# A change to a kernel

A Trainium2 kernel in raw Bass. Each change is traced through the code before it is run; then its result is given, and at the end why.

## The inputs

From the reference program:

~~~python
kernel_name = 'mk_gnn_resnorm_d4_gnn_r16_d8a6ab'
~~~

The reference program's inputs, by name, type and shape:

~~~text
x: float32 [6250, 128]
src: int32 [206250]
dst: int32 [206250]
edge_attr_50: float32 [206250, 50]
edge_type_16: int32 [206250]
edge_weight: float32 [206250]
node_type_8: int32 [6250]
L0_gnn_W: float32 [128, 128]
L0_gnn_att_src: float32 [4, 32]
L0_gnn_att_dst: float32 [4, 32]
L0_gnn_gat_bias: float32 [128]
L0_gnn_skip_W: float32 [128, 128]
L0_gnn_skip_b: float32 [128]
L0_gnn_ln_g: float32 [128]
L0_gnn_ln_b: float32 [128]
L1_gnn_Wlin: float32 [128, 128]
L1_gnn_blin: float32 [128]
L1_gnn_gamma: float32 [128]
L1_gnn_beta: float32 [128]
L1_gnn_Wg: float32 [128, 128]
L1_gnn_bg: float32 [128]
L2_gnn_type_emb: float32 [8, 128]
L2_gnn_Wk: float32 [256, 128]
L2_gnn_Wq: float32 [256, 128]
L2_gnn_Wv: float32 [256, 128]
L2_gnn_rel_scale: float32 [16, 8]
L2_gnn_Wo: float32 [128, 128]
L2_gnn_bo: float32 [128]
L2_gnn_Wskip: float32 [256, 128]
L2_gnn_gamma: float32 [128]
L2_gnn_beta: float32 [128]
L3_gnn_mlp_w1: float32 [128, 50]
L3_gnn_mlp_b1: float32 [128]
L3_gnn_mlp_w2: float32 [128, 128]
L3_gnn_mlp_b2: float32 [128]
L3_gnn_lin1_w: float32 [128, 128]
L3_gnn_lin2_w: float32 [128, 128]
L3_gnn_lin2_b: float32 [128]
L3_gnn_lin_w: float32 [128, 128]
L3_gnn_lin_b: float32 [128]
~~~

## The kernel

This version passes the check below. Parts that the changes do not touch are left out, as marked.

~~~python
from contextlib import ExitStack
import numpy as np
import concourse.bass as bass
from concourse import mybir
F32 = mybir.dt.float32
BF16 = mybir.dt.bfloat16
I32 = mybir.dt.int32
U32 = mybir.dt.uint32
ALU = mybir.AluOpType
ACT = mybir.ActivationFunctionType
AX = mybir.AxisListType
P = 128
N = 6250
E = 206250
KT = 4
SLOTS = 4
ROUND = KT * SLOTS
NR = -(-E // (P * ROUND))
T = NR * ROUND
# ... lines 20 to 25 left out
CN = CT * P
NC = -(-(N + P) // CN)
NP = NC * CN
NT = NP // P
HALF = ROUND // 2
RW = ROUND * P
PAIRS = NR // 2
RELQ = -(-NR // 4)
DEEP = 2 * SLOTS
H0, C0 = 4, 32
H2, C2 = 8, 16
# ... lines 37 to 42 left out
GW = P + Z0
KVW = 2 * P + H2
NTYPE, NREL, NG = 8, 16, 50
PIECES = 3
TY = 64 + NTYPE
BIG = 1e30
# ... lines 49 to 55 stand in the diff
    def mark(self, ins):
        ins.then_inc(self.sem, 1)
        self.n += 1
    def settle(self):
        self.engine.wait_ge(self.sem, self.base + self.n)
    def link(self, ins):
        self.mark(ins)
        self.settle()
class Arena:
    def __init__(self, tensor, lo, hi):
        self.t, self.at, self.hi = tensor, lo, hi
# ... lines 67 to 82 left out
def build(nc, a, out):
    ctx = ExitStack()
    with ctx:
# ... lines 86 to 88 left out
        def sem(name):
            layer_sems.append(nc.alloc_semaphore(name=name))
            return layer_sems[-1]
        passed = {e: nc.alloc_semaphore(name=f"passed_{e}") for e in ("sync", "gpsimd", "scalar", "vector", "tensor")}
        def met(engine, i=None):
            if isinstance(i, int):
                return
            name = {nc.sync: "sync", nc.gpsimd: "gpsimd", nc.scalar: "scalar", nc.vector: "vector", nc.tensor: "tensor"}[engine]
            engine.sem_inc(passed[name], 1)
# ... lines 98 to 101 left out
        def sems(name, n=SLOTS):
            return [sem(f"{name}{b}") for b in range(n)]
# ... lines 104 to 108 left out
        kv_d = scratch("hgt_kv_table", (NP, 2 * P))
        q_d = scratch("hgt_q_table", (NP, P))
        tab3_d = scratch("schnet_table", (NP, P))
        rel_d = scratch("relation_rows", (P, (T + ROUND) * H2))
        brk_d = scratch("segment_breaks", (2, TP * P * P))
        tbrk_d = scratch("tile_breaks", (2, TP * P))
        xT = sb("xT", [P, NP])
        xn = sb("xn", [P, NT, P])
        AC = sb("AC", [P, T * 2 * H0])
        PM = sb("PM", [P, T * H2])
        TMP = sb("TMP", [P, TW])
# ... lines 120 to 123 left out
        iota_f = sb("iota_f", [P, P])
        iota_p = sb("iota_p", [P, 1])
        ident = sb("ident", [P, P])
        ones = sb("ones", [P, P])
        padneg = sb("padneg", [P, ROUND])
        asd = sb("asd", [P, NT, 2 * H0])
        dinv = sb("dinv", [P, NT])
# ... lines 131 to 133 left out
        WB = sb("WB", [P, 5 * P])
        rows = sb("rows", [P, 3 * P])
# ... lines 136 to 142 left out
        PS = [ctx.enter_context(nc.psum_tensor(f"ps{i}", [P, 2, 512], F32)) for i in range(4)]
# ... lines 144 to 152 left out
        acc1 = AC[:, 0:NP]
        hkeep = AC[:, NP:2 * NP].rearrange("p (t f) -> p t f", f=P)
        def table_rows(d, c, width):
            return d[bass.ds(c * CN, CN), 0:width].rearrange("(t p) f -> p t f", p=P)
        def row_bc(name, n=P, parts=P):
            return a[name].partition_broadcast(parts)
# ... lines 159 to 166 left out
        A = Arena(TMP, 0, TW)
# ... lines 168 to 175 left out
        prev_i = A.take(TP * P, dtype=I32)
        next_i = A.take(TP * P, dtype=I32)
        rows_l = A.take(TP, P)
# ... lines 179 to 185 stand in the diff
        ip = A.take(1, dtype=I32)
        by_att = A.take(P)
        starts, stops = prev_i.bitcast(F32), next_i.bitcast(F32)
        A = Arena(AC, 0, T * 2 * H0)
        h_rows = A.take(NT, TAB0)
        piece, rest = A.take(NT, H0), A.take(NT, H0)
# ... lines 192 to 199 left out
        with nc.Block() as block:
# ... lines 201 to 250 left out
            def _(act):
# ... lines 252 to 257 left out
                for n in range(GROUPS):
                    tiles = slice(n * GROUP, n * GROUP + len(group_tiles(n)))
                    products = group_bank(n)[:, 0:len(group_tiles(n)) * ROW0].rearrange("p (t f) -> p t f", f=ROW0)
# ... lines 261 to 275 left out
            def _(dve):
# ... lines 277 to 284 left out
                s.mark(dve.tensor_copy(iota_f[:, :], iw))
                s.mark(dve.tensor_copy(iota_p[:, :], ip))
# ... lines 287 to 292 stand in the diff
                first_t, first_n, last_t, last_b, first_r = (marks[:, j, :] for j in range(5))
# ... lines 294 to 303 left out
                for hi in STORED:
                    left = asd[:, lo:hi, H0:2 * H0]
                    dve.wait_ge(evac, 2 * -(-hi // GROUP))
                    for j in range(PIECES):
                        kept = h_rows[:, lo:hi, P + H0:TAB0].bitcast(BF16)[:, :, j * H0:(j + 1) * H0]
                        sp_.link(dve.tensor_copy(kept, left))
                        if j < PIECES - 1:
                            sp_.link(dve.tensor_copy(piece[:, lo:hi, :], kept))
                            sp_.link(dve.tensor_tensor(rest[:, lo:hi, :], left, piece[:, lo:hi, :], ALU.subtract))
                            left = rest[:, lo:hi, :]
# ... lines 314 to 347 left out
        def newton(dve, s, r, v, w):
            s.link(dve.tensor_tensor(w, r, r, ALU.mult))
            s.link(dve.tensor_tensor(w, w, v, ALU.mult))
            s.link(dve.tensor_scalar(w, w, -0.5, 1.5, ALU.mult, ALU.add))
            s.link(dve.tensor_tensor(r, r, w, ALU.mult))
        def rstd_act(act, ln_done, vr, rs, var_ready, rstd_ready, count, extra=0):
# ... lines 354 to 357 left out
        def either(engine, program):
            narrow = engine.value_load(narrow_i[0:1, 0:1], min_val=0, max_val=1)
            with engine.If(narrow > 0):
                program(True)
            with engine.Else():
                program(False)
        def first_node(engine, tile):
            return engine.value_load(first_i[0:1, bass.ds(tile, 1)], min_val=0, max_val=N)
# ... lines 366 to 392 left out
        def onehot(dve, dst, n):
# ... lines 394 to 399 stand in the diff
        ohT_done, oh_done, msg_done, agg, acc_step = (sem("gat_dst_onehot"), sem("gat_onehot"), sem("gat_messages"), sem("gat_sums"), sem("gat_added"))
# ... lines 401 to 404 left out
        A = Arena(PM, T, T * H2)
# ... lines 406 to 413 left out
        A = Arena(TMP, 0, TW)
        by_node = A.take(2, GW)
# ... lines 416 to 742 left out
        ld, staged, mm, read, used, fs, acts, vrdy, rrdy, lnd, xt, xc = (sem("gat_end_loads"), sem("gat_end_staged"), sem("gat_end_products"),
            sem("gat_end_read"), sem("gat_end_used"), sem("gat_end_dve"), sem("gat_end_exp"), sem("gat_end_var"), sem("gat_end_rstd"),
            sem("gat_end_ln"), sem("gat_end_x_t"), sem("gat_end_x_copied"))
        A = Arena(PM, 0, T * H2)
# ... lines 747 to 768 left out
        def keep_x(act, c, banks, xt, xc):
            for j in range(PARTS):
                act.wait_ge(xt, PARTS * c + j + 1)
                met(act)
                nc.scalar.copy(xT[:, bass.ds(c * CN + j * PN, PN)], psv(banks[j], PN)).then_inc(xc, 1)
        with nc.Block() as block:
            @block.sync
            def _(sp):
                for j, n_ in enumerate(("L0_gnn_gat_bias", "L0_gnn_skip_b", "L0_gnn_ln_g", "L0_gnn_ln_b")):
                    sp.dma_start(rb[:, j, :], row_bc(n_)).then_inc(ld, 16)
                sp.wait_ge(ld, 64)
# ... lines 780 to 866 left out
        ld, staged, mm, lin, bs, bact, used, stored, row_free = (sem("gcn_loads"), sem("gcn_staged"), sem("gcn_products"), sem("gcn_linear"),
            sem("gcn_dve"), sem("gcn_act"), sem("gcn_used"), sem("gcn_stored"), sem("gcn_row_free"))
        A = Arena(TMP, 0, TW)
        ys = A.take(CN)
        hrow = A.take(CT, P)
        A = Arena(PM, 0, T * H2)
        x1 = A.take(NP)
        sq = A.take(N)
        with nc.Block() as block:
# ... lines 876 to 927 left out
            def _(dve):
# ... lines 929 to 944 left out
                with dve.Fori(0, NC) as c:
# ... lines 946 to 951 left out
                    dve.tensor_copy(hkeep[:, bass.ds(c * CT, CT), :], hrow).then_inc(used, 1)
        gath, oh_done, agg, acc_step = sems("gcn_gathered", DEEP), sem("gcn_onehot"), sem("gcn_sums"), sem("gcn_added")
        ty_ready, ty_done, rel_mm, rel_kept, rel_stored = (sem("gcn_edge_types"), sem("gcn_type_onehot"), sem("gcn_rel_product"), sem("gcn_rel_kept"),
                                                           sems("gcn_rel_stored", 2))
        rel_ld, rel_done = sem("gcn_rel_loads"), sem("gcn_rel_pieces")
# ... lines 957 to 977 stand in the diff
        with nc.Block() as block:
            @block.sync
            def _(sp):
                def load_types(i):
                    sp.dma_start(types, a["rel_row"][0, i * RW:(i + 1) * RW].partition_broadcast(KINDS)).then_inc(ty_ready, 16)
# ... lines 983 to 988 stand in the diff
                sp.dma_start(WB[:, 4 * P:5 * P], a["L2_gnn_Wo"]).then_inc(hp_ld, 16)
                sp.dma_start(emb_T, a["L2_gnn_type_emb_T"]).then_inc(hp_ld, 16)
                sp.dma_start(out_bias, a["L2_gnn_bo"].partition_broadcast(NTYPE)).then_inc(hp_ld, 16)
                sp.wait_ge(hp, 4)
                for j in range(3):
                    sp.dma_start(tyrow[32 * j:32 * j + NTYPE, :], a["type_row"][0].partition_broadcast(NTYPE)).then_inc(tr_ld, 16)
# ... lines 995 to 1000 stand in the diff
                    if n >= DEEP:
                        pool.wait_ge(agg, n - DEEP + 1 + SLOTS)
                    for k in range(KT):
                        pool.indirect_dma_start(out=g[n % DEEP][:, k, :], out_offset=None, in_=tab1_d,
                                                in_offset=bass.IndirectOffsetOnAxis(ap=src_idx[:, n * KT + k:n * KT + k + 1], axis=0)).then_inc(gath[n % DEEP], 16)
            @block.tensor
            def _(pe):
                pe.sem_inc(agg, SLOTS)
# ... lines 1009 to 1015 stand in the diff
                        for t in range(ROUND):
                            m = nc.tensor.matmul(rel_ps[par][:, t, :], oh16[:, par, t * P:(t + 1) * P], relb, start=True, stop=True)
                        m.then_inc(rel_mm, 1)
# ... lines 1019 to 1021 left out
                        for b in range(SLOTS):
# ... lines 1023 to 1025 left out
                            for k in range(KT):
# ... lines 1027 to 1029 left out
                                else:
# ... lines 1031 to 1050 stand in the diff
            @block.vector
            def _(dve):
                def edge_onehot(i, par):
                    dve.tensor_tensor(oh[:, par, :, :], iota_ps.unsqueeze(1).to_broadcast([P, ROUND, P]),
                                      over(lr[:, bass.ds(i * ROUND, ROUND)], P, ROUND, P), ALU.is_equal).then_inc(oh_done, 1)
# ... lines 1056 to 1058 left out
                def program(narrow):
                    def round_(j, i, par, last):
                        if not last:
                            dve.wait_ge(rel_mm, i + 1)
                            edge_types(i + 1, 1 - par)
# ... lines 1064 to 1080 stand in the diff
                        s.link(dve.tensor_scalar(above[:, j:j + 1], iota_p[0:KINDS, :], float((j + 1) * NREL), -1.0, ALU.is_ge, ALU.mult))
                    s.link(dve.scalar_tensor_tensor(kind, above[:, 0:1], float(NREL), iota_p[0:KINDS, :], ALU.mult, ALU.add))
                    s.mark(dve.scalar_tensor_tensor(rel_iota, above[:, 1:2], float(NREL), kind, ALU.mult, ALU.add))
# ... lines 1084 to 1090 left out
                def type_rows():
# ... lines 1092 to 1098 left out
                    for j in range(3):
                        part_ = T8b[32 * j:32 * j + NTYPE, :]
                        s.link(dve.tensor_copy(part_, t8))
                        if j < 2:
                            s.link(dve.tensor_copy(t8b, part_))
# ... lines 1104 to 1109 stand in the diff
                dve.sem_inc(hp, 1)
                dve.wait_ge(hp, 4)
                dve.memset(acc1, 0.0).then_inc(acc_step, 1)
                dve.tensor_copy(iota_ps, iota_f[:, :]).then_inc(acc_step, 1)
                dve.wait_ge(acc_step, 2)
                dve.sem_inc(acc_step, 6)
                rel_pieces()
# ... lines 1117 to 1317 stand in the diff
        ohT_done, oh_done, msg_done, agg, acc_step, scored = (sem("hgt_dst_onehot"), sem("hgt_onehot"), sem("hgt_messages"), sem("hgt_sums"), sem("hgt_added"),
# ... lines 1319 to 1329 left out
        A = Arena(PM, 0, T * H2)
# ... lines 1331 to 1333 left out
        A = Arena(TMP, 0, TW)
# ... lines 1335 to 1337 left out
        by_node = A.take(2, KVW - P)
        relw = A.take(2, 4, ROUND, H2)
# ... lines 1340 to 1631 left out
        var_ready, rstd_ln, rstd_ready = [[sem(f"hgt_end_{k}{j}") for j in range(2)] for k in ("var", "rstd_ln", "rstd")]
        y_ready, elu_ln, elu_ready, scaled, normed = (sem("hgt_end_y"), sem("hgt_end_relu"), sem("hgt_end_exp"), sem("hgt_end_scaled"), sem("hgt_end_x"))
        x_t, x_copied, row_mm, row_copied, stored = (sem("hgt_end_x_t"), sem("hgt_end_x_copied"), sem("sch_products"), sem("sch_copied"), sem("sch_stored"))
        bt, fs, cd, cs = sem("sch_bias"), sem("hgt_end_dve"), sem("sch_cutoff"), sem("sch_sin")
        A = Arena(TMP, 0, TW)
# ... lines 1637 to 1639 left out
        st = A.take(NT, 6)
# ... lines 1641 to 1647 left out
        reference = ref_b[:, (NR - 1) % 2, 0:1]
# ... lines 1649 to 1658 stand in the diff
                sp.dma_start(cw, a["w_et"]).then_inc(w_ld, 16)
                for n in range(GROUPS4):
                    sp.wait_ge(row_copied, n + 1)
                    sp.dma_start(tab3_d[columns_of(n), :].rearrange("(t p) f -> p t f", p=P), y[:, nodes_of(n), :]).then_inc(stored, 16)
                sp.wait_ge(stored, 16 * GROUPS4)
# ... lines 1664 to 1675 left out
            def _(pe):
                for k in range(4):
                    at, ps = sums_t(k)
# ... lines 1679 to 1698 left out
                def turn_x(n):
                    pe.wait_ge(normed, tiles_of(n)[-1] + 1)
                    if n >= 2:
                        pe.wait_ge(x_copied, n - 1)
                    for k, t_ in enumerate(tiles_of(n)):
                        m = nc.tensor.transpose(group_ps(n % 2, n)[:, k, :], xn[:, t_, :], ident[:, :])
                    m.then_inc(x_t, 1)
# ... lines 1706 to 1731 left out
                def rstds(j, k):
                    at = span_of(BATCHES[j])
                    act.wait_ge(var_ready[k], j + 1)
                    nc.scalar.activation(w["rstd"][:, at], w["var"][:, at], ACT.Ln).then_inc(rstd_ln[k], 1)
                    act.wait_ge(rstd_ln[k], j + 1)
                    nc.scalar.activation(w["rstd"][:, at], w["rstd"][:, at], ACT.Exp, scale=-0.5).then_inc(rstd_ready[k], 1)
                def exps(j):
                    for n in range(*BATCHES[j]):
                        act.wait_ge(y_ready, n + 1)
                        nc.scalar.activation(t[:, nodes_of(n), :], y[:, nodes_of(n), :], ACT.Relu, scale=-1.0).then_inc(elu_ln, 1)
                    for n in range(*BATCHES[j]):
                        act.wait_ge(elu_ln, n + 1)
                        nc.scalar.activation(t[:, nodes_of(n), :], t[:, nodes_of(n), :], ACT.Exp, scale=-1.0).then_inc(elu_ready, 1)
                def norm(j):
                    act.wait_ge(scaled, j + 1)
                    for t_ in tiles_in(BATCHES[j]):
                        nc.scalar.activation(xn[:, t_, :], t[:, t_, :], ACT.Identity, scale=w["rstd"][:, t_:t_ + 1], bias=w["shift"][:, t_:t_ + 1]).then_inc(normed, 1)
                def keep_x(n):
                    act.wait_ge(x_t, n + 1)
                    nc.scalar.copy(skip[:, nodes_of(n), :], group_ps(n % 2, n)).then_inc(x_copied, 1)
# ... lines 1752 to 1754 left out
                def finish(lo, hi):
                    keep_x(lo)
                    for n in range(lo, hi):
                        if n + 1 < hi:
                            keep_x(n + 1)
                        keep_rows(n)
# ... lines 1761 to 1830 left out
                    s.link(dve.tensor_scalar(w["shift"][:, at], w["mean2"][:, at], 0.5, None, ALU.mult))
                    for t_ in tiles_in(BATCHES[j]):
                        s.mark(dve.scalar_tensor_tensor(y[:, t_, :], t[:, t_, :], w["shift"][:, t_:t_ + 1], gamma, ALU.subtract, ALU.mult))
# ... lines 1834 to 1836 left out
                            m = dve.scalar_tensor_tensor(y[:, t_, :], y[:, t_, :], w["rstd"][:, t_:t_ + 1], beta, ALU.mult, ALU.add)
# ... lines 1838 to 1855 left out
                def scales(j):
                    dve.wait_ge(rstd_ready[1], j + 1)
                    scale_and_shift(dve, s, w, span_of(BATCHES[j]))
                    dve.sem_inc(scaled, 1)
# ... lines 1860 to 1889 left out
        z_mm, sp_act, sp_done, w_mm, msg_done, oh_done, agg, acc_step, softs = (sem("sch_z"), sem("sch_log"), sem("sch_softplus"), sem("sch_filters"),
            sem("sch_messages"), sem("sch_onehot"), sem("sch_sums"), sem("sch_added"), sem("sch_act"))
        A = Arena(PM, 0, T * H2)
# ... lines 1893 to 1897 left out
        A = Arena(TMP, after_cw, TW)
# ... lines 1899 to 1905 left out
            def _(sp):
                def load_attr(i):
                    sp.dma_start(attr[:, i % 2, :], a["attrT"][:, i * RW:(i + 1) * RW]).then_inc(attr_ready[i % 2], 16)
                for i in range(2):
                    load_attr(i)
                for i in range(NR - 2):
                    sp.wait_ge(z_mm, (i + 1) * SLOTS)
                    load_attr(i + 2)
# ... lines 1914 to 2012 left out
        ld, mm, used, fs, acts, vrdy, rrdy, lnd, z_act, st = (sem("sch_end_loads"), sem("sch_end_products"), sem("sch_end_used"), sem("sch_end_dve"),
            sem("sch_end_soft"), sem("sch_end_var"), sem("sch_end_rstd"), sem("sch_end_ln"), sem("sch_end_log"), sem("sch_end_stored"))
        A = Arena(TMP, 0, TW)
# ... lines 2016 to 2023 left out
            def _(sp):
                sp.dma_start(lb, row_bc("L3_gnn_lin_b")).then_inc(ld, 16)
                with sp.Fori(0, NC) as c:
                    sp.wait_ge(used, c + 1)
                    met(sp)
                    sp.dma_start(table_rows(out, c, P), xn[:, bass.ds(c * CT, CT), :]).then_inc(st, 16)
                sp.wait_ge(st, 16 * NC)
# ... lines 2031 to 2080 left out
    def edges(v, fill, shift=0):
# ... lines 2082 to 2118 left out
~~~

## The check

Each version is built for the chip and then run in the instruction-level simulator with its race detector on. The run must end, and the outputs must be finite and agree with the reference within bounds. A version can fail by a data race, a semaphore race, a deadlock, NaN or inf, wrong values, a read of memory that it has not written, or a refusal by the build. The simulator fills memory that was never written with NaN and refuses most reads of bytes that still belong to an earlier tile. The race detector takes semaphore waits and drains, with what follows from them, as order. Queue order serves between TensorE's matmuls and transposes, except in the row-tile case below; on another engine it does not order a compute instruction's write after an earlier compute instruction's read, whatever the distance. It also counts as data races, when nothing orders them, two engines on one PSUM bank and 32-partition quadrant, reads included; two matmuls from different row tiles of one tiling mode into one bank and quadrant; and two Pool instructions in which different Q7 cores both read or both write the same 16 partitions, the cores being counted from each operand's start partition. A wait on an engine's compute instruction covers its earlier compute instructions. Most reads of SBUF or PSUM bytes last written under another tensor's name are refused, padding included.

## Change 1, to the kernel above

~~~diff
--- before.py
+++ after.py
@@ -49,7 +49,8 @@
 LN_EPS, BN_EPS, SM_EPS = 1e-5, 1e-5, 1e-16
 LN2 = float(np.log(2.0))
 SP_CAP = 20.0
-TW = 5658
+TW = 5660
+PACE, LAG = 62, 60
 class Steps:
     def __init__(self, engine, sem, base=0):
         self.engine, self.sem, self.base, self.n = engine, sem, base, 0
@@ -179,7 +180,7 @@
         marks = A.take(5, TP, dtype=I32)
         bounds = A.take(2 * NR, dtype=I32)
         span = A.take(NR)
-        nar, away = A.take(1), A.take(1)
+        nar, away, ahead = A.take(1), A.take(1), A.take(1)
         base = A.take(TP)
         any_brk = A.take(2, TP)
         iw = A.take(P, dtype=I32)
@@ -287,6 +288,9 @@
                 s.link(dve.tensor_tensor(span, bounds[:, NR:2 * NR], bounds[:, 0:NR], ALU.subtract))
                 s.link(dve.tensor_reduce(nar, span, AX.X, ALU.max))
                 s.link(dve.tensor_scalar(nar, nar, float(P), None, ALU.is_lt))
+                s.link(dve.scalar_tensor_tensor(span, iota_f[:, 0:NR], -float(PACE), bounds[:, 0:NR], ALU.mult, ALU.add))
+                s.link(dve.tensor_reduce(ahead, span, AX.X, ALU.min))
+                s.link(dve.scalar_tensor_tensor(nar, ahead, -float(LAG), nar, ALU.is_ge, ALU.mult))
                 s.mark(dve.tensor_copy(narrow_i[:, :], nar[0:1, :]))
                 s.mark(dve.tensor_scalar(away, nar, -1.0, None, ALU.mult))
                 dve.wait_ge(ld_marks, 16)
@@ -394,6 +398,42 @@
             return dve.tensor_tensor(
                 dst, iota_f[:, :].unsqueeze(1).to_broadcast([P, KT, P]),
                 over(lr[:, bass.ds(n * KT, KT)], P, KT, P), ALU.is_equal)
+        GROUPS4 = -(-NT // KT)
+        BATCHES = ((0, 4), (4, 8), (8, GROUPS4))
+        def tiles_of(n):
+            return range(n * KT, min((n + 1) * KT, NT))
+        def tiles_in(batch):
+            return range(batch[0] * KT, min(batch[1] * KT, NT))
+        def span_of(batch):
+            return slice(batch[0] * KT, min(batch[1] * KT, NT))
+        def group_ps(bank, n):
+            return PS[bank // 2][:, bank % 2, 0:len(tiles_of(n)) * P].rearrange("p (k f) -> p k f", f=P)
+        def variance(dve, s, st, w, at):
+            me, mo = st[:, at, 1], st[:, at, 4]
+            s.mark(dve.tensor_tensor(w["diff"][:, at], me, mo, ALU.subtract))
+            s.mark(dve.scalar_tensor_tensor(w["var"][:, at], st[:, at, 2], P * LN_EPS, st[:, at, 5], ALU.add, ALU.add))
+            s.mark(dve.tensor_tensor(w["mean2"][:, at], me, mo, ALU.add))
+            s.settle()
+            s.link(dve.scalar_tensor_tensor(w["diff"][:, at], w["diff"][:, at], 0.25, w["diff"][:, at], ALU.mult, ALU.mult))
+            s.link(dve.scalar_tensor_tensor(w["var"][:, at], w["var"][:, at], 1.0 / P, w["diff"][:, at], ALU.mult, ALU.add))
+        def scale_and_shift(dve, s, w, at):
+            newton(dve, s, w["rstd"][:, at], w["var"][:, at], w["diff"][:, at])
+            s.link(dve.scalar_tensor_tensor(w["shift"][:, at], w["mean2"][:, at], -0.5, w["rstd"][:, at], ALU.mult, ALU.mult))
+        def nodes_of(n):
+            return slice(tiles_of(n)[0], tiles_of(n)[-1] + 1)
+        def columns_of(n):
+            return slice(tiles_of(n)[0] * P, (tiles_of(n)[-1] + 1) * P)
+        def first_round(u):
+            r = -(-(KT * P * (u + 1) + LAG) // PACE) + 1
+            return r if r < NR else None
+        def due(i, stages):
+            return [(u, i - first_round(u)) for u in range(GROUPS4) if first_round(u) is not None and 0 <= i - first_round(u) < stages]
+        def left_over(narrow, stages):
+            if not narrow:
+                return [(u, k) for u in range(GROUPS4) for k in range(stages)]
+            begun = [u for u in range(GROUPS4) if first_round(u) is not None]
+            rest = [(u, k) for u in begun for k in range(stages) if first_round(u) + k >= NR]
+            return rest + [(u, k) for k in range(stages) for u in range(len(begun), GROUPS4)]
         g_ready = [sems(f"gat_gathered{par}_") for par in range(2)]
         tile_brk_ready = sem("gat_tile_breaks")
         lr_ready, ad_ready, brk_ready = sem("gat_local_dst"), sems("gat_dst_rows", 2), sems("gat_breaks", 2)
@@ -957,21 +997,50 @@
         A = Arena(TMP, 0, TW)
         oh = A.take(2, ROUND, P)
         g = [A.take(KT, P) for _ in range(3)]
-        A = Arena(xT, 0, NP)
         KINDS = PIECES * NREL
+        A = Arena(PM, 0, T * H2)
+        g += [A.take(KT, P) for _ in range(DEEP - 3)]
+        oh8b = A.take(NP, parts=TY, dtype=BF16)
         types = A.take(RW, parts=KINDS, dtype=I32)
         oh16 = A.take(2, RW, parts=KINDS, dtype=BF16)
         rel, relf, relb = A.take(H2, parts=KINDS), A.take(H2, parts=KINDS), A.take(H2, parts=KINDS, dtype=BF16)
         above, kind = A.take(2, parts=KINDS), A.take(1, parts=KINDS)
         relw = A.take(2, 4, ROUND, H2)
-        t8, t8b = A.take(4 * P, parts=NTYPE), A.take(4 * P, parts=NTYPE)
-        A = Arena(PM, 0, 2560)
-        g += [A.take(KT, P) for _ in range(DEEP - 3)]
+        kvq = PM[:, A.at:A.at + KT * 3 * P].rearrange("p (k f) -> p k f", f=3 * P)
+        t8, t8b = PM[0:NTYPE, A.at:A.at + 4 * P], PM[0:NTYPE, A.at + 4 * P:A.at + 8 * P]
+        A = Arena(PM, A.at + KT * 3 * P, T * H2)
+        st = A.take(NT, 6)
+        bg = A.take(P)
+        A = Arena(rows, P, 3 * P)
+        w = {k: A.take(NT) for k in ("diff", "var", "mean2", "rstd", "shift")}
+        mx, nmx, sums, lse = (asd[:, :, :].rearrange("p t h -> p (t h)")[:, j * NT:(j + 1) * NT] for j in range(4))
+        skip = xT[:, :].rearrange("p (t f) -> p t f", f=P)
         hp_ld, tr_ld, hp_mm, hp = sem("hgt_prep_loads"), sem("hgt_prep_type_rows"), sem("hgt_prep_type"), sem("hgt_prep_dve")
+        end_ld, acc_t, x_read, top_ready, logs, end_var, end_ln, end_rstd, end_scaled = (sem("gcn_end_loads"), sem("gcn_end_acc_t"),
+            sem("gcn_end_acc_read"), sem("gcn_end_max"), sem("gcn_end_logs"), sem("gcn_end_var"), sem("gcn_end_ln"), sem("gcn_end_rstd"), sem("gcn_end_scaled"))
+        end_x, x_t, x_copied, kvq_mm, kvq_copied, stored, end_dve = (sem("gcn_end_x"), sem("gcn_end_x_t"), sem("gcn_end_x_copied"), sem("hgt_products"),
+            sem("hgt_copied"), sem("hgt_stored"), sem("gcn_end_dve"))
         emb_T, out_bias = cols[:, 0:NTYPE], rows[0:NTYPE, 0:P]
         T8b = WA[0:TY, 0:2 * P].bitcast(BF16)
-        tyrow = PM[0:TY, 2560:2560 + NP].bitcast(I32)
-        oh8b = PM[0:TY, 2560 + NP:2560 + NP + NP // 2].bitcast(BF16)
+        tyrow = xT[0:TY, 0:NP].bitcast(I32)
+        STAGES = 8
+        TAIL = sum(first_round(u) is not None for u in range(GROUPS4))
+        bank_x, bank_y, bank_z = PS[0][:, 1, :], PS[1][:, 1, :], PS[3][:, 0, :]
+        def by_tiles(bank, u):
+            return bank[:, 0:len(tiles_of(u)) * P].rearrange("p (k f) -> p k f", f=P)
+        def staging(u):
+            return kvq if u < GROUPS4 - 1 else TMP[:, RW:RW + KT * 3 * P].rearrange("p (k f) -> p k f", f=3 * P)
+        def rest(narrow):
+            left = left_over(narrow, STAGES)
+            if not narrow:
+                return left
+            return [(u, k) for u, k in left if u < TAIL or k < 5] + [(u, k) for u in range(TAIL, GROUPS4) for k in range(5, STAGES)]
+        by_node = AC[:, 0:NP].rearrange("p (t f) -> p t f", f=P)
+        TYPE_STEPS = 17
+        def begun(u, narrow):
+            return min(u, TAIL) if narrow else u
+        def turned_by(u, narrow):
+            return GROUPS4 if narrow and u >= TAIL else u + 1
         type_of = cols[0:TY, NTYPE:NTYPE + 1]
         iota_ps, rel_iota = PS[3][:, 1, 0:P], PS[3][0:KINDS, 1, P:P + 1]
         rel_ps = [PS[2][:, j, 0:ROUND * H2].rearrange("p (t h) -> p t h", h=H2) for j in range(2)]
@@ -983,6 +1052,7 @@
                 for j in range(PIECES):
                     sp.dma_start(rel[j * NREL:(j + 1) * NREL, :], a["L2_gnn_rel_scale"]).then_inc(rel_ld, 16)
                 load_types(0)
+                sp.dma_start(bg, row_bc("L1_gnn_bg")).then_inc(end_ld, 16)
                 for j, n_ in enumerate(("L2_gnn_Wk", "L2_gnn_Wv", "L2_gnn_Wq", "L2_gnn_Wskip")):
                     sp.dma_start(WB[:, j * P:(j + 1) * P], a[n_][0:P, :]).then_inc(hp_ld, 16)
                     sp.dma_start(typ[:, j * P:(j + 1) * P], a[n_][P:2 * P, :]).then_inc(hp_ld, 16)
@@ -995,6 +1065,7 @@
                 for i in range(NR - 1):
                     sp.wait_ge(ty_done, i + 1)
                     load_types(i + 1)
+                sp.wait_ge(end_ld, 16)
             @block.gpsimd
             def _(pool):
                 for n in range(NR * SLOTS):
@@ -1009,7 +1080,46 @@
                 pe.wait_ge(hp_ld, 176)
                 nc.tensor.matmul(PS[3][0:NTYPE, 0, :], emb_T, typ[:, 0:4 * P], start=True, stop=True).then_inc(hp_mm, 1)
                 def program(narrow):
+                    def product(u, j):
+                        t_ = tiles_of(u)[j]
+                        bank = (bank_x, bank_z, bank_y, bank_z)[j]
+                        if t_ >= 2:
+                            pe.wait_ge(kvq_copied, 2 * (t_ - 1))
+                        if j == 0:
+                            pe.wait_ge(x_copied, u + 1)
+                            pe.wait_ge(x_read, turned_by(u, narrow))
+                        if j == 2:
+                            pe.wait_ge(x_copied, turned_by(u, narrow))
+                        if t_ == 0:
+                            pe.wait_ge(hp, TYPE_STEPS)
+                        nc.tensor.matmul(bank, AC[:, NP + t_ * P:NP + (t_ + 1) * P], WB[:, 0:4 * P], start=True, stop=False, skip_group_check=True)
+                        nc.tensor.matmul(bank, oh8b[:, t_ * P:(t_ + 1) * P], T8b, start=False, stop=True, skip_group_check=True).then_inc(kvq_mm, 1)
+                    def unit(u, k):
+                        if k == 0:
+                            r = first_round(u)
+                            pe.wait_ge(acc_step, r + 7 if narrow and r is not None else NR + 8 if narrow else T + 8)
+                            if u:
+                                pe.wait_ge(x_read, u)
+                                pe.wait_ge(kvq_copied, 2 * KT * begun(u, narrow))
+                            for j, t_ in enumerate(tiles_of(u)):
+                                m = nc.tensor.transpose(by_tiles(bank_x, u)[:, j, :], AC[:, t_ * P:(t_ + 1) * P], ident[:, :])
+                            m.then_inc(acc_t, 1)
+                        if k == 4:
+                            pe.wait_ge(end_x, tiles_of(u)[-1] + 1)
+                            if u:
+                                pe.wait_ge(x_copied, u)
+                                pe.wait_ge(kvq_copied, 2 * KT * begun(u, narrow))
+                            for j, t_ in enumerate(tiles_of(u)):
+                                m = nc.tensor.transpose(by_tiles(bank_y, u)[:, j, :], xn[:, t_, :], ident[:, :])
+                            m.then_inc(x_t, 1)
+                        if k in (5, 6):
+                            for j in range(len(tiles_of(u))):
+                                if j // 2 == k - 5:
+                                    product(u, j)
                     def round_(j, i, par, last):
+                        if narrow:
+                            for u, k in due(i, STAGES):
+                                unit(u, k)
                         pe.wait_ge(ty_done, i + 1)
                         pe.wait_ge(rel_kept, i + 1)
                         met(pe, i)
@@ -1031,20 +1141,67 @@
                                     m = nc.tensor.matmul(PS[b % 2][:, 0, k * P:(k + 1) * P], row_, o, start=True, stop=True)
                             m.then_inc(agg, 1)
                     rounds(pe, round_, narrow)
+                    for u, k in rest(narrow):
+                        unit(u, k)
                 either(pe, program)
             @block.scalar
             def _(act):
                 act.sem_inc(rel_kept, 2)
-                for q in range(RELQ):
-                    rounds_ = range(4 * q, min(4 * q + 4, NR))
-                    if q >= 2:
-                        act.wait_ge(rel_stored[q % 2], 16 * (q // 2))
-                    for i in rounds_:
-                        act.wait_ge(rel_mm, i + 2)
-                        nc.scalar.copy(relw[:, q % 2, i % 4, :, :], rel_ps[i % 2]).then_inc(rel_kept, 1)
-                    act.wait_ge(rel_kept, rounds_[-1] + 3)
-                    act.dma_start(rel_d[:, rounds_[0] * ROUND * H2:(rounds_[-1] + 1) * ROUND * H2],
-                                  relw[:, q % 2, 0:len(rounds_), :, :].rearrange("p r t h -> p (r t h)")).then_inc(rel_stored[q % 2], 16)
+                def program(narrow):
+                    def unit(u, k):
+                        at = nodes_of(u)
+                        if k == 1:
+                            act.wait_ge(top_ready, u + 1)
+                            for t_ in tiles_of(u):
+                                m = nc.scalar.activation(hkeep[:, t_, :], by_node[:, t_, :], ACT.Exp, bias=nmx[:, t_:t_ + 1], accum_out=sums[:, t_:t_ + 1])
+                            m.then_inc(logs, 1)
+                            act.wait_ge(logs, 2 * u + 1)
+                            nc.scalar.activation(sums[:, at], sums[:, at], ACT.Ln).then_inc(logs, 1)
+                        if k == 2:
+                            act.wait_ge(end_var, u + 1)
+                            nc.scalar.activation(w["rstd"][:, at], w["var"][:, at], ACT.Ln).then_inc(end_ln, 1)
+                            act.wait_ge(end_ln, u + 1)
+                            nc.scalar.activation(w["rstd"][:, at], w["rstd"][:, at], ACT.Exp, scale=-0.5).then_inc(end_rstd, 1)
+                        if k == 3:
+                            act.wait_ge(end_scaled, u + 1)
+                            for t_ in tiles_of(u):
+                                nc.scalar.activation(xn[:, t_, :], by_node[:, t_, :], ACT.Identity, scale=w["rstd"][:, t_:t_ + 1],
+                                                     bias=w["shift"][:, t_:t_ + 1]).then_inc(end_x, 1)
+                        if k == 4:
+                            act.wait_ge(x_t, u + 1)
+                            nc.scalar.copy(hkeep[:, at, :], by_tiles(bank_y, u)).then_inc(x_copied, 1)
+                        if k in (5, 6):
+                            for j, t_ in enumerate(tiles_of(u)):
+                                if j // 2 != k - 5:
+                                    continue
+                                if j == 0 and 0 < u < GROUPS4 - 1:
+                                    act.wait_ge(stored, 32 * u)
+                                bank = (bank_x, bank_z, bank_y, bank_z)[j]
+                                act.wait_ge(kvq_mm, t_ + 1)
+                                nc.scalar.copy(staging(u)[:, j, :], bank[:, 0:3 * P]).then_inc(kvq_copied, 1)
+                                nc.scalar.copy(skip[:, t_, :], bank[:, 3 * P:4 * P]).then_inc(kvq_copied, 1)
+                        if k == 7:
+                            act.wait_ge(kvq_copied, 2 * at.stop)
+                            rows_ = staging(u)[:, 0:len(tiles_of(u)), :]
+                            act.dma_start(kv_d[columns_of(u), :].rearrange("(t p) f -> p t f", p=P), rows_[:, :, 0:2 * P]).then_inc(stored, 16)
+                            act.dma_start(q_d[columns_of(u), :].rearrange("(t p) f -> p t f", p=P), rows_[:, :, 2 * P:3 * P]).then_inc(stored, 16)
+                    for q in range(RELQ):
+                        rounds_ = range(4 * q, min(4 * q + 4, NR))
+                        if q >= 2:
+                            act.wait_ge(rel_stored[q % 2], 16 * (q // 2))
+                        for i in rounds_:
+                            act.wait_ge(rel_mm, i + 2)
+                            nc.scalar.copy(relw[:, q % 2, i % 4, :, :], rel_ps[i % 2]).then_inc(rel_kept, 1)
+                            if narrow:
+                                for u, k in due(i, STAGES):
+                                    unit(u, k)
+                        act.wait_ge(rel_kept, rounds_[-1] + 3)
+                        act.dma_start(rel_d[:, rounds_[0] * ROUND * H2:(rounds_[-1] + 1) * ROUND * H2],
+                                      relw[:, q % 2, 0:len(rounds_), :, :].rearrange("p r t h -> p (r t h)")).then_inc(rel_stored[q % 2], 16)
+                    for u, k in rest(narrow):
+                        unit(u, k)
+                either(act, program)
+                act.wait_ge(stored, 32 * GROUPS4)
                 act.dma_start(rel_d[:, T * H2:(T + ROUND) * H2], ones[:, 0:ROUND * H2]).then_inc(rel_stored[RELQ % 2], 16)
                 for j in range(2):
                     act.wait_ge(rel_stored[j], 16 * len(range(j, RELQ + 1, 2)))
@@ -1064,17 +1221,52 @@
                             dve.wait_ge(agg, (i + 1) * SLOTS)
                             edge_onehot(i + 1, 1 - par)
                         if narrow:
-                            w = AC[:, bass.ds(first_node(dve, i * ROUND), P)]
+                            at = AC[:, bass.ds(first_node(dve, i * ROUND), P)]
                             dve.wait_ge(agg, (i + 2) * SLOTS)
                             dve.wait_ge(acc_step, i + 8)
-                            dve.tensor_tensor(w, w, PS[par][:, 0, 0:P], ALU.add).then_inc(acc_step, 1)
+                            dve.tensor_tensor(at, at, PS[par][:, 0, 0:P], ALU.add).then_inc(acc_step, 1)
+                            for u, k in due(i, STAGES):
+                                unit(u, k)
                         else:
                             for b in range(SLOTS):
                                 accumulate(dve, acc_step, agg, SLOTS, i, b, narrow, lambda first: AC[:, bass.ds(first, P)],
                                            lambda bank, c: PS[bank][:, 0, c:c + P])
+                    def unit(u, k):
+                        at = nodes_of(u)
+                        t = by_node[:, at, :]
+                        if k == 0:
+                            dve.wait_ge(acc_t, u + 1)
+                            e.link(dve.tensor_tensor(t, by_tiles(bank_x, u), hkeep[:, at, :], ALU.add))
+                            dve.sem_inc(x_read, 1)
+                            if u == 0:
+                                dve.wait_ge(end_ld, 16)
+                            for t_ in tiles_of(u):
+                                e.mark(dve.scalar_tensor_tensor(by_node[:, t_, :], by_node[:, t_, :], dinv[:, t_:t_ + 1], bg, ALU.mult, ALU.add))
+                            e.settle()
+                            e.link(dve.tensor_reduce(mx[:, at], t, AX.X, ALU.max))
+                            e.link(dve.tensor_scalar(nmx[:, at], mx[:, at], -1.0, None, ALU.mult))
+                            dve.sem_inc(top_ready, 1)
+                        if k == 1:
+                            dve.wait_ge(logs, 2 * u + 2)
+                            e.link(dve.tensor_tensor(lse[:, at], sums[:, at], mx[:, at], ALU.add))
+                            for t_ in tiles_of(u):
+                                e.mark(dve.scalar_tensor_tensor(by_node[:, t_, :], by_node[:, t_, :], lse[:, t_:t_ + 1], xn[:, t_, :], ALU.subtract, ALU.add))
+                            e.settle()
+                            for t_ in tiles_of(u):
+                                e.mark(dve.bn_stats(out=st[:, t_, :], in_=by_node[:, t_, :]))
+                            e.settle()
+                            variance(dve, e, st, w, at)
+                            dve.sem_inc(end_var, 1)
+                        if k == 2:
+                            dve.wait_ge(end_rstd, u + 1)
+                            scale_and_shift(dve, e, w, at)
+                            dve.sem_inc(end_scaled, 1)
+                    e = Steps(dve, end_dve)
                     edge_types(0, 0)
                     edge_onehot(0, 0)
                     rounds(dve, round_, narrow)
+                    for u, k in rest(narrow):
+                        unit(u, k)
                 def rel_pieces():
                     s = Steps(dve, rel_done)
                     for j in range(2):
@@ -1104,6 +1296,7 @@
                             s.link(dve.tensor_tensor(t8, t8, t8b, ALU.subtract))
                     dve.wait_ge(tr_ld, 48)
                     s.link(dve.tensor_scalar(oh8b, tyrow, type_of, None, ALU.is_equal))
+                    assert 4 + s.n == TYPE_STEPS, s.n
                 dve.memset(tyrow, 0).then_inc(hp, 1)
                 dve.memset(type_of, -1.0).then_inc(hp, 1)
                 dve.memset(T8b, 0.0).then_inc(hp, 1)
@@ -1117,201 +1310,6 @@
                 dve.sem_inc(rel_mm, 1)
                 type_rows()
                 either(dve, program)
-        GROUPS4 = -(-NT // KT)
-        BATCHES = ((0, 4), (4, 8), (8, GROUPS4))
-        def tiles_of(n):
-            return range(n * KT, min((n + 1) * KT, NT))
-        def tiles_in(batch):
-            return range(batch[0] * KT, min(batch[1] * KT, NT))
-        def span_of(batch):
-            return slice(batch[0] * KT, min(batch[1] * KT, NT))
-        def group_ps(bank, n):
-            return PS[bank // 2][:, bank % 2, 0:len(tiles_of(n)) * P].rearrange("p (k f) -> p k f", f=P)
-        def variance(dve, s, st, w, at):
-            me, mo = st[:, at, 1], st[:, at, 4]
-            s.mark(dve.tensor_tensor(w["diff"][:, at], me, mo, ALU.subtract))
-            s.mark(dve.scalar_tensor_tensor(w["var"][:, at], st[:, at, 2], P * LN_EPS, st[:, at, 5], ALU.add, ALU.add))
-            s.mark(dve.tensor_tensor(w["mean2"][:, at], me, mo, ALU.add))
-            s.settle()
-            s.link(dve.scalar_tensor_tensor(w["diff"][:, at], w["diff"][:, at], 0.25, w["diff"][:, at], ALU.mult, ALU.mult))
-            s.link(dve.scalar_tensor_tensor(w["var"][:, at], w["var"][:, at], 1.0 / P, w["diff"][:, at], ALU.mult, ALU.add))
-        def scale_and_shift(dve, s, w, at):
-            newton(dve, s, w["rstd"][:, at], w["var"][:, at], w["diff"][:, at])
-            s.link(dve.scalar_tensor_tensor(w["shift"][:, at], w["mean2"][:, at], -0.5, w["rstd"][:, at], ALU.mult, ALU.mult))
-        ld, acc_t, t_read, top_ready, logs, lse_ready, var_ready, rstd_ready, rstd_ln, scaled = (
-            sem("gcn_end_loads"), sem("gcn_end_acc_t"), sem("gcn_end_acc_read"), sem("gcn_end_max"), sem("gcn_end_logs"), sem("gcn_end_exps"),
-            sem("gcn_end_var"), sem("gcn_end_rstd"), sem("gcn_end_rstd_ln"), sem("gcn_end_scaled"))
-        normed, x_t, x_copied, kvq_mm, ev_act, ev_dve, stored, fs = (sem("gcn_end_x"), sem("gcn_end_x_t"), sem("gcn_end_x_copied"), sem("hgt_products"),
-            sem("hgt_copied_act"), sem("hgt_copied_dve"), sems("hgt_stored", 3), sem("gcn_end_dve"))
-        A = Arena(TMP, 0, TW)
-        kvq = A.take(3, KT, 3 * P)
-        st = A.take(NT, 6)
-        w = {k: A.take(NT) for k in ("diff", "var", "mean2", "rstd", "shift")}
-        mx, nmx, sums, lse = A.take(NT), A.take(NT), A.take(NT), A.take(NT)
-        bg = A.take(P)
-        t = PM[:, 0:NP].rearrange("p (t f) -> p t f", f=P)
-        junk = acc1.rearrange("p (t f) -> p t f", f=P)
-        skip = xT[:, :].rearrange("p (t f) -> p t f", f=P)
-        def by_act(n):
-            return n < BATCHES[0][1] * KT or n % 2 == 0
-        ACT_TILES = [n for n in range(NT) if by_act(n)]
-        DVE_TILES = [n for n in range(NT) if not by_act(n)]
-        def copied(engine, upto):
-            acts, dves = sum(n < upto for n in ACT_TILES), sum(n < upto for n in DVE_TILES)
-            if acts:
-                engine.wait_ge(ev_act, 2 * acts)
-            if dves:
-                engine.wait_ge(ev_dve, 2 * dves)
-        with nc.Block() as block:
-            @block.sync
-            def _(sp):
-                sp.dma_start(bg, row_bc("L1_gnn_bg")).then_inc(ld, 16)
-                for n in range(GROUPS4):
-                    lo, hi = tiles_of(n)[0], tiles_of(n)[-1] + 1
-                    copied(sp, hi)
-                    met(sp)
-                    rows_ = kvq[:, n % 3, 0:hi - lo, :]
-                    sp.dma_start(kv_d[lo * P:hi * P, :].rearrange("(t p) f -> p t f", p=P), rows_[:, :, 0:2 * P]).then_inc(stored[n % 3], 16)
-                    sp.dma_start(q_d[lo * P:hi * P, :].rearrange("(t p) f -> p t f", p=P), rows_[:, :, 2 * P:3 * P]).then_inc(stored[n % 3], 16)
-                for j in range(3):
-                    sp.wait_ge(stored[j], 32 * len(range(j, GROUPS4, 3)))
-                sp.wait_ge(ld, 16)
-            @block.tensor
-            def _(pe):
-                def turn_sums(batch):
-                    for n in range(*batch):
-                        if n >= 2:
-                            pe.wait_ge(t_read, n - 1)
-                        for k, t_ in enumerate(tiles_of(n)):
-                            m = nc.tensor.transpose(group_ps(n % 2, n)[:, k, :], AC[:, t_ * P:(t_ + 1) * P], ident[:, :])
-                        m.then_inc(acc_t, 1)
-                def turn_x(n):
-                    pe.wait_ge(normed, tiles_of(n)[-1] + 1)
-                    if n >= 2:
-                        pe.wait_ge(x_copied, n - 1)
-                    for k, t_ in enumerate(tiles_of(n)):
-                        m = nc.tensor.transpose(group_ps(2 + n % 2, n)[:, k, :], xn[:, t_, :], ident[:, :])
-                    m.then_inc(x_t, 1)
-                def products(n):
-                    pe.wait_ge(x_copied, n + 1)
-                    for t_ in tiles_of(n):
-                        if t_ >= 4:
-                            copied(pe, t_ - 3)
-                        ps = PS[2 + t_ % 4 // 2][:, t_ % 2, :]
-                        nc.tensor.matmul(ps, xT[:, t_ * P:(t_ + 1) * P], WB[:, 0:4 * P], start=True, stop=False, skip_group_check=True)
-                        nc.tensor.matmul(ps, oh8b[:, t_ * P:(t_ + 1) * P], T8b, start=False, stop=True, skip_group_check=True).then_inc(kvq_mm, 1)
-                for batch in BATCHES:
-                    turn_sums(batch)
-                for lo, hi in BATCHES:
-                    turn_x(lo)
-                    for n in range(lo, hi):
-                        if n + 1 < hi:
-                            turn_x(n + 1)
-                        products(n)
-            @block.scalar
-            def _(act):
-                def exps(j):
-                    act.wait_ge(top_ready, j + 1)
-                    for t_ in tiles_in(BATCHES[j]):
-                        m = nc.scalar.activation(junk[:, t_, :], t[:, t_, :], ACT.Exp, bias=nmx[:, t_:t_ + 1], accum_out=sums[:, t_:t_ + 1])
-                    m.then_inc(logs, 1)
-                    act.wait_ge(logs, 2 * j + 1)
-                    at = span_of(BATCHES[j])
-                    nc.scalar.activation(sums[:, at], sums[:, at], ACT.Ln).then_inc(logs, 1)
-                def rstds(j):
-                    at = span_of(BATCHES[j])
-                    act.wait_ge(var_ready, j + 1)
-                    nc.scalar.activation(w["rstd"][:, at], w["var"][:, at], ACT.Ln).then_inc(rstd_ln, 1)
-                    act.wait_ge(rstd_ln, j + 1)
-                    nc.scalar.activation(w["rstd"][:, at], w["rstd"][:, at], ACT.Exp, scale=-0.5).then_inc(rstd_ready, 1)
-                def norm(j):
-                    act.wait_ge(scaled, j + 1)
-                    for t_ in tiles_in(BATCHES[j]):
-                        nc.scalar.activation(xn[:, t_, :], t[:, t_, :], ACT.Identity, scale=w["rstd"][:, t_:t_ + 1], bias=w["shift"][:, t_:t_ + 1]).then_inc(normed, 1)
-                def keep_x(n):
-                    act.wait_ge(x_t, n + 1)
-                    lo, hi = tiles_of(n)[0] * P, (tiles_of(n)[-1] + 1) * P
-                    nc.scalar.copy(xT[:, lo:hi].rearrange("p (k f) -> p k f", f=P), group_ps(2 + n % 2, n)).then_inc(x_copied, 1)
-                def copies(n):
-                    for t_ in tiles_of(n):
-                        if by_act(t_):
-                            if t_ == tiles_of(n)[0] and n >= 3:
-                                act.wait_ge(stored[n % 3], 32 * (n // 3))
-                            act.wait_ge(kvq_mm, t_ + 1)
-                            nc.scalar.copy(kvq[:, n % 3, t_ % KT, :], PS[2 + t_ % 4 // 2][:, t_ % 2, 0:3 * P]).then_inc(ev_act, 1)
-                            nc.scalar.copy(skip[:, t_, :], PS[2 + t_ % 4 // 2][:, t_ % 2, 3 * P:4 * P]).then_inc(ev_act, 1)
-                def finish(lo, hi):
-                    keep_x(lo)
-                    for n in range(lo, hi):
-                        if n + 1 < hi:
-                            keep_x(n + 1)
-                        copies(n)
-                exps(0)
-                exps(1)
-                rstds(0)
-                norm(0)
-                finish(*BATCHES[0])
-                exps(2)
-                rstds(1)
-                norm(1)
-                finish(*BATCHES[1])
-                rstds(2)
-                norm(2)
-                finish(*BATCHES[2])
-            @block.vector
-            def _(dve):
-                s = Steps(dve, fs)
-                def logits(j):
-                    for n in range(*BATCHES[j]):
-                        at = slice(tiles_of(n)[0], tiles_of(n)[-1] + 1)
-                        dve.wait_ge(acc_t, n + 1)
-                        s.link(dve.tensor_tensor(t[:, at, :], group_ps(n % 2, n), hkeep[:, at, :], ALU.add))
-                        dve.sem_inc(t_read, 1)
-                        for t_ in tiles_of(n):
-                            s.mark(dve.scalar_tensor_tensor(t[:, t_, :], t[:, t_, :], dinv[:, t_:t_ + 1], bg, ALU.mult, ALU.add))
-                        s.settle()
-                        s.mark(dve.tensor_reduce(mx[:, at], t[:, at, :], AX.X, ALU.max))
-                    s.settle()
-                    at = span_of(BATCHES[j])
-                    s.link(dve.tensor_scalar(nmx[:, at], mx[:, at], -1.0, None, ALU.mult))
-                    dve.sem_inc(top_ready, 1)
-                def residual(j):
-                    at = span_of(BATCHES[j])
-                    dve.wait_ge(logs, 2 * j + 2)
-                    s.link(dve.tensor_tensor(lse[:, at], sums[:, at], mx[:, at], ALU.add))
-                    for t_ in tiles_in(BATCHES[j]):
-                        s.mark(dve.scalar_tensor_tensor(t[:, t_, :], t[:, t_, :], lse[:, t_:t_ + 1], xn[:, t_, :], ALU.subtract, ALU.add))
-                    s.settle()
-                    for t_ in tiles_in(BATCHES[j]):
-                        s.mark(dve.bn_stats(out=st[:, t_, :], in_=t[:, t_, :]))
-                    s.settle()
-                    variance(dve, s, st, w, at)
-                    dve.sem_inc(var_ready, 1)
-                def scales(j):
-                    dve.wait_ge(rstd_ready, j + 1)
-                    scale_and_shift(dve, s, w, span_of(BATCHES[j]))
-                    dve.sem_inc(scaled, 1)
-                def copies(j):
-                    for t_ in tiles_in(BATCHES[j]):
-                        if not by_act(t_):
-                            n = t_ // KT
-                            if t_ % KT == 1 and n >= 3:
-                                dve.wait_ge(stored[n % 3], 32 * (n // 3))
-                            dve.wait_ge(kvq_mm, t_ + 1)
-                            dve.tensor_copy(kvq[:, n % 3, t_ % KT, :], PS[2 + t_ % 4 // 2][:, t_ % 2, 0:3 * P]).then_inc(ev_dve, 1)
-                            dve.tensor_copy(skip[:, t_, :], PS[2 + t_ % 4 // 2][:, t_ % 2, 3 * P:4 * P]).then_inc(ev_dve, 1)
-                dve.wait_ge(ld, 16)
-                logits(0)
-                logits(1)
-                residual(0)
-                logits(2)
-                scales(0)
-                residual(1)
-                scales(1)
-                residual(2)
-                copies(1)
-                scales(2)
-                copies(2)
         layer_ends()
         g_ready = [sems(f"hgt_gathered{par}_") for par in range(2)]
         lr_ready, q_ready, rel_ready = sems("hgt_local_dst", 2), sems("hgt_q_rows", 2), sems("hgt_rel_rows", 2)
@@ -1649,10 +1647,6 @@
         def sums_t(k):
             lo, hi = k * ZB, min(k * ZB + ZB, NT)
             return slice(lo, hi), PS[k // 2][:, k % 2, 0:(hi - lo) * ZW].rearrange("p (t z) -> p t z", z=ZW)
-        def nodes_of(n):
-            return slice(tiles_of(n)[0], tiles_of(n)[-1] + 1)
-        def columns_of(n):
-            return slice(tiles_of(n)[0] * P, (tiles_of(n)[-1] + 1) * P)
         with nc.Block() as block:
             @block.sync
             def _(sp):
~~~

### Trace

1. Hunks in order.
 - `TW` 5658→5660, with `PACE, LAG = 62, 60`.
 - The setup arena gains `ahead`. `nar` gains a second condition, computed from `iota_f`, `bounds` and `span`.
 - The helpers (`GROUPS4`, `tiles_of`, `variance` and others) move up; `first_round`, `due` and `left_over` are new.
 - The GCN layout changes: types, `oh16`, `relw`, `oh8b`, `kvq`, `st` and `bg` go in PM, `tyrow` in `xT`, `w` in `rows`, and `mx..lse` in `asd`.
 - SP loads `bg`. PE, ACT and DVE gain `unit(u, k)`, and ACT gains `either`.
 - The old gcn_end block is removed.

2. Constants. NR = ceil(206250/2048) = 101. N+P = 6378, so NP is about 6400, NT 50 and GROUPS4 13 (the CT line is left out). `first_round(0)` = ceil(572/62)+1 = 11. `first_round(10)` = ceil(5692/62)+1 = 93. `first_round(11)` = 102, which gives None. TAIL is 11. Starts are 8 or 9 rounds apart and there are 8 stages, so no two units overlap. Unit 10 ends at round 100, the last round.

3. Setup. Does the new `scalar_tensor_tensor` read something unfinished? `iota_f` is only marked, but the preceding `s.link` settles the total count, so it is complete. `iota_f[:, 0:NR]` has 101 of 128 columns. Each new write to `span`, `ahead` or `nar` is linked. One more column is covered by TW+2.

4. Could a later round still add into group u's nodes? `nar` stays 1 only if first(i) ≥ 62i−60. With r = `first_round(u)`, 62(r−1)−60 ≥ 512(u+1), so rounds r−1 and later touch only higher columns. Rounds through r−2 are needed. `acc_step` starts at 2+6 = 8, and round i leaves i+9. PE waits for `r + 7`, which is round r−2 finished. For u=0 that is 18, round 9. For u ≥ 11 the wait is NR+8 = 109, which is 100+9. The window ends at most at 6378, below `hkeep`. If the pace fails, the wide program runs.

5. Wide program: all units come after the rounds and wait for T+8. The accumulate body is left out; one increment per tile fits this count. The wide unit order is u-major with `begun` = u and `turned_by` = u+1, and the counts are 8u copies and u+1 reads. These match what has been issued.

6. PM layout in words: g 5·512 = 2560; `oh8b` 3200 → 5760; types 2048 → 7808; `oh16` 2048 → 9856; rel, relf, relb 20 → 9876; above, kind 3 → 9879; `relw` 1024 → 10903; `kvq` 1536 → 12439; `st` 300 → 12739; `bg` 128 → 12867. The limit T·H2 is 12928, so it fits. `w` takes 250 of the last 256 columns of `rows` and misses `out_bias`. The four statistics take 200 of 400 columns in `asd`.

7. Aliases. `t8` and `t8b` lie inside `kvq`, and `tyrow` under `skip` in `xT`. Could ACT write them too early? ACT's first write waits on `kvq_mm`, and PE's first product waits `hp` ≥ 17. The assertion ties that number to the last type step, the one that reads `tyrow` and writes `oh8b`. That closes both, as well as `bank_z` = PS[3] bank 0, which held the type product. The omitted type lines must contribute 5 steps: the visible ones are 3+4+1 = 8, and 13 are needed.

8. PSUM banks. Rounds use PS[0] and PS[1] bank 0, PS[2] both banks and PS[3] bank 1 (`iota_ps`). Units use PS[0] bank 1, PS[1] bank 1 and PS[3] bank 0, so they are disjoint by bank. Products go x, z, y, z, and tile t waits for 2(t−1) copies, meaning tiles through t−2. For z that is exactly its previous user. For x at j=0, the transposed sums are covered by `x_read`. For y at j=2, the transposed x is covered by `x_copied`. The next unit's k=0 and k=4 wait for 8u copies (8·min(u, TAIL) in the narrow program).

9. Tail, narrow: (11,0) waits for 88 copies from units 0..10. (12,0) waits `x_read` 12. (12,4) waits `x_copied` 12, given by ACT's (11,4). Product 44 waits `x_read` 13, because bank x also held unit 12's sums; DVE's (12,0) comes earlier in its order. Product 46 waits `x_copied` 13, and ACT issues (12,4) before (11,5). Product 48 waits for 94 copies, and 49 for 96. No cycle appears.

10. Deadlock within the rounds, at r=11. DVE's k=0 in round 11 waits `acc_t` from the start of PE's round 11, which waits only for DVE's round 9. ACT's k=1 at round 12 waits DVE's round 11. DVE's k=1 at round 12 waits ACT's round 12, whose `rel_mm` comes from PE's round 12 and needs `ty_done` 13 from DVE's round 11. PE's k=4 at round 15 waits ACT's k=3 at 14, which waits DVE's k=2 at 13. PE's k=6 at 17 waits for copies ACT makes at 16. Every edge points backward or to the same round without return.

11. ACT buffers. `hkeep` takes exp output after `top_ready`, and the DVE sum that reads it is linked before that. The transposed x is copied there after `logs` has shown the exps finished. `xn` is overwritten after `end_scaled`, following DVE's settled read. `kvq` is reused after `stored` ≥ 32u, which is everything issued, so the shared semaphore is not ambiguous. Each DMA pair waits `kvq_copied` 2·stop first, 100 for the last.

12. Group 12 stages in TMP[2048:3584], the second half of `oh`. Do one-hots still get read there? ACT waits `kvq_mm`, incremented by PE after all its rounds, and a wait covers the earlier instructions. DVE's writes there precede those PE reads. Nothing collides.

13. DVE `unit`: each in-place step is linked or marked and settled, and the `sem_inc` calls come after the settle. `bg` is waited for with `end_ld` at u=0. Instructions have at most one PSUM input, which the Trainium skill's PSUM page on VectorE inputs allows. `e` is created fresh in each branch, and one branch runs.

14. Removed names (`copied`, `by_act`, `t`, `junk`) are not used in the printed later code before a definition there can exist. `skip` keeps its meaning, `round_`'s local is renamed `at`, and `w` stays the dictionary. `due(i, ...)` needs an integer i in the narrow program. The body of `rounds` is left out; `met`'s integer test shows that such calls exist.

15. Weighing: no fault follows from the printed lines. The riskiest access is PE and DVE working on AC columns while rounds still add, closed by `acc_step >= r + 7` with the pace condition. Residual risk lies in the unseen `rounds` and type-step count. The forecast is a pass.

Verdict before the run: it passes the check (chance of passing: 82 in 100).

### Result

The version passed the check.

## Why change 1 passed

A near version deadlocked:

~~~text
DeadlockException: Deadlock detected!
simulate(): machine quiescent with 16 timeline(s) still parked — deadlock:
  core 0 I-29648: parked on SemWait { wait: SyncWait { sync_type: semaphore, id: 126, ant_name: Some("gcn_type_onehot"), wait_mode: sem_ge_imm, wait_value: Some(19), wait_reg: None }, receive_overhead_ns: 0 }
  core 0 I-30744: parked on SemWait { wait: SyncWait { sync_type: semaphore, id: 123, ant_name: Some("gcn_sums"), wait_mode: sem_ge_imm, wait_value: Some(69), wait_reg: None }, receive_overhead_ns: 8 }
[cut]
~~~

From that version to this one:

~~~diff
--- before.py
+++ after.py
@@ -1113,9 +1113,8 @@
                                 m = nc.tensor.transpose(by_tiles(bank_y, u)[:, j, :], xn[:, t_, :], ident[:, :])
                             m.then_inc(x_t, 1)
-                        if k == 5:
-                            for j in range(min(3, len(tiles_of(u)))):
-                                product(u, j)
-                        if k == 6 and len(tiles_of(u)) == KT:
-                            product(u, 3)
+                        if k in (5, 6):
+                            for j in range(len(tiles_of(u))):
+                                if j // 2 == k - 5:
+                                    product(u, j)
                     def round_(j, i, par, last):
                         if narrow:
@@ -1174,5 +1173,5 @@
                         if k in (5, 6):
                             for j, t_ in enumerate(tiles_of(u)):
-                                if (j == 3) != (k == 6):
+                                if j // 2 != k - 5:
                                     continue
                                 if j == 0 and 0 < u < GROUPS4 - 1:
~~~

The place most easily broken is a narrow-round cycle between PE and ACT. PE's `round_` runs its due `unit` first and only then issues the relation matmul that raises `rel_mm`. ACT in round i first waits `rel_mm` at i + 2, then runs its own unit. So a PE unit must never need an ACT copy made in the same round.

`product` waits `kvq_copied` ≥ 2·(t_−1). For j = 2 that includes this unit's tile 0, and for j = 3 its tile 1. ACT copies both at k = 5. The line `if j // 2 == k - 5` puts products 2 and 3 at k = 6, one round later. Products 0 and 1 need only the previous unit's tiles.

The near version issued product 2 at k = 5. Unit 0 reaches that at round 11 + 5 = 16. PE waits for two copies, ACT waits for `rel_mm` 18, and PE's round-16 matmul, behind the blocked product, would supply it.

The message fits. Sixteen finished rounds leave `gcn_sums` at 4 + 64 = 68, so the wait for 69 is likely Pool's at n = 72. `gcn_type_onehot` stands at 18, so the wait for 19 is likely SP's. Both are downstream; the printed part does not show the PE and ACT waits. The rule comes from the code's own waits and program order.

On a chip. No chip run of this version is shown, and a pass in the simulator leaves that open.

The trace in hindsight. The forecast was right. Step 10 decided it: it placed "PE's k=6 at 17" after ACT's copies at 16, and step 8 read the count correctly as tiles through t−2. Recounted, the starts at 11 and 93, `acc_step` 18 and 109, the PM total 12867 of 12928, and the tail counts 88, 94 and 96 all stand. Step 5 rested on the left-out accumulate body, step 7 on five unprinted steps, and step 14 on the left-out `rounds`. The build passing its assertion settles the type-step count, and the check passing supports the `rounds` assumption. Which branch ran is not printed, so the wide branch's count of T + 8 may be not run.

To carry over. When staged work is interleaved into rounds on several engines, check for each stage whether its wait needs another engine's same-round work, and whether that engine first waits for something the blocked engine issues later in that round.
